# GpSimd: a chained elementwise operation on the second window set's preparation buffers, before the fast/fallback branch

A Trainium2 kernel in raw Bass, reviewed for correctness before it was run.

## The reference

~~~python
import numpy as np
import jax
import jax.numpy as jnp
def _softmax(x, axis=-1):
    return jax.nn.softmax(x, axis=axis)
def _gelu(x):
    return jax.nn.gelu(x, approximate=True)
def _silu(x):
    return jax.nn.silu(x)
def _sigmoid(x):
    return jax.nn.sigmoid(x)
def _layernorm(x, axis=-1, eps=1e-05):
    m = jnp.mean(x, axis=axis, keepdims=True)
    v = jnp.var(x, axis=axis, keepdims=True)
    return (x - m) / jnp.sqrt(v + eps)
def _scatter_add(tgt, idx, src, axis=0):
    return tgt.at[idx].add(src)
def _segment_sum(src, seg, n):
    return jax.ops.segment_sum(src, seg, n)
kernel_name = 'mk_gnn_resnorm_d1_gnn_r32_179265'
def setup_inputs(seed: int=0):
    np.random.seed(seed)
    _w = jnp.asarray
    def _rec_inputs():
        import jax
        import jax.numpy as jnp
        _gk = jax.random.key(seed)
        x = -0.0003713 + 1 * jax.random.normal(jax.random.fold_in(_gk, 1), (3125, 128), jnp.float32)
        src = jax.random.randint(jax.random.fold_in(_gk, 2), (50000,), 0, 3125, jnp.int32)
        dst = jax.random.randint(jax.random.fold_in(_gk, 3), (50000,), 0, 3125, jnp.int32)
        _o = jnp.argsort(dst, stable=True)
        src = src[_o]
        dst = dst[_o]
        return (x, src, dst)
    x, src, dst = _rec_inputs()
    def _L0_gnn_setup():
        import jax, jax.numpy as jnp
        import numpy as np
        N_NODES = 3125
        N_EDGES = 18750
        H = 128
        NUM_STEPS = 5
        key = jax.random.key(seed)
        ks = jax.random.split(key, 8)
        s = 0.05
        return {'x': jax.random.normal(ks[0], (N_NODES, H), dtype=jnp.float32), 'edge_index': jax.random.randint(ks[1], (2, N_EDGES), 0, N_NODES, dtype=jnp.int64), 'W_msg': jax.random.normal(ks[2], (H, H), dtype=jnp.float32) * s, 'b_msg': jax.random.normal(ks[3], (H,), dtype=jnp.float32) * s, 'W_ih': jax.random.normal(ks[4], (3 * H, H), dtype=jnp.float32) * s, 'W_hh': jax.random.normal(ks[5], (3 * H, H), dtype=jnp.float32) * s, 'b_ih': jax.random.normal(ks[6], (3 * H,), dtype=jnp.float32) * s, 'b_hh': jax.random.normal(ks[7], (3 * H,), dtype=jnp.float32) * s}
    _L0_gnn_all = _L0_gnn_setup()
    _L0_gnn_in = {k: v for k, v in _L0_gnn_all.items() if k in ('W_msg', 'b_msg', 'W_ih', 'W_hh', 'b_ih', 'b_hh')}
    del _L0_gnn_all
    return {'x': x, 'src': src, 'dst': dst, 'L0_gnn_W_msg': _L0_gnn_in['W_msg'], 'L0_gnn_b_msg': _L0_gnn_in['b_msg'], 'L0_gnn_W_ih': _L0_gnn_in['W_ih'], 'L0_gnn_W_hh': _L0_gnn_in['W_hh'], 'L0_gnn_b_ih': _L0_gnn_in['b_ih'], 'L0_gnn_b_hh': _L0_gnn_in['b_hh']}
def reference(x, src, dst, L0_gnn_W_msg, L0_gnn_b_msg, L0_gnn_W_ih, L0_gnn_W_hh, L0_gnn_b_ih, L0_gnn_b_hh):
    import jax
    import jax.numpy as jnp
    def _L0_gnn_ref(x, edge_index, W_msg, b_msg, W_ih, W_hh, b_ih, b_hh):
        import jax, jax.numpy as jnp
        import numpy as np
        N_NODES = 3125
        N_EDGES = 18750
        H = 128
        NUM_STEPS = 5
        num_nodes = x.shape[0]
        row, col = (edge_index[0], edge_index[1])
        def step(h, _):
            messages = h[col] @ W_msg.T + b_msg
            agg = jax.ops.segment_sum(messages, row, num_segments=num_nodes)
            gi = agg @ W_ih.T + b_ih
            gh = h @ W_hh.T + b_hh
            i_r, i_z, i_n = jnp.split(gi, 3, axis=-1)
            h_r, h_z, h_n = jnp.split(gh, 3, axis=-1)
            r = jax.nn.sigmoid(i_r + h_r)
            z = jax.nn.sigmoid(i_z + h_z)
            n = jnp.tanh(i_n + r * h_n)
            h_new = (1.0 - z) * n + z * h
            return (h_new, None)
        h, _ = jax.lax.scan(step, x, None, length=NUM_STEPS)
        return h
    edge_index = jnp.stack([src, dst])
    x = _layernorm(x + _L0_gnn_ref(x, edge_index, L0_gnn_W_msg, L0_gnn_b_msg, L0_gnn_W_ih, L0_gnn_W_hh, L0_gnn_b_ih, L0_gnn_b_hh), axis=-1)
    return x
_drawn_inputs = setup_inputs
def setup_inputs(seed=0):
    import zlib
    import numpy as np
    out = dict(_drawn_inputs(seed))
    spreads = {}
    factors = {}
    for name, (base, spread) in spreads.items():
        noise = np.random.default_rng([zlib.crc32(name.encode()), seed]).standard_normal(out[name].shape)
        drawn = base * np.exp(spread * noise) if base else spread * noise
        out[name] = jnp.asarray(drawn.astype(out[name].dtype))
    for name, factor in factors.items():
        out[name] = (out[name] * factor).astype(out[name].dtype)
    return out
~~~

## The kernel before

This version passed the check below.

Parts that the change does not touch are left out, as marked.

~~~python
from contextlib import ExitStack
import concourse.bass as bass
from concourse import mybir
ALU = mybir.AluOpType
ACT = mybir.ActivationFunctionType
F32 = mybir.dt.float32
F32R = mybir.dt.float32r
F16 = mybir.dt.float16
BF16 = mybir.dt.bfloat16
I32 = mybir.dt.int32
U16 = mybir.dt.uint16
P = 128
H = 128
STEPS = 5
EPS = 1e-5
ROUND = 1.5 * 2.0 ** 23
GROUP = 16
RANGES = P // GROUP
WIN = 384
CHUNKS = WIN // P
REPEAT = 128
BANKS = 8
BANK = 512
PAIR = 2
LAG = 2
COUNT_BANKS = (6, 7)
RING = 3
SLOTS = 4
MIXED_SLOTS = 5
LINE = 32
R_BANK, Z_BANK, IN_BANK, HN_BANK = 0, 1, 2, 7
AGG_BANKS = (4, 5)
MSG_BANKS = (3, 6)
MIXED_BANK = 6
LEGS = (("upper", 0), ("lower", 0), ("upper", 1), ("mixed", 3), ("upper", 2), ("lower", 1), ("lower", 2))
ORDER = (0, 1, 2, 3, 4, 5, 6, 12, 7, 8, 9, 10, 11)
EARLY = 8
def gnn_kernel(nc, x, src, dst, w_msg, b_msg, w_ih, w_hh, b_ih, b_hh, out):
    N = x.shape[0]
    E = src.shape[0]
    KT = -(-N // P)
    GT = P // GROUP
    TAIL = N - (KT - 1) * P
    GLAST = -(-TAIL // GROUP)
    KLAST = GLAST * GROUP
    NG = (KT - 1) * GT + GLAST
    SETS = 2
    GS = NG // SETS
    RB = NG * GROUP // RANGES
    HB = RB // 2
    NP = RANGES * RB
    WORDS = NP // 2
    DR = 125
    DW = E // DR
    UNITS = -(-KT // 2)
    RW = 2 * WORDS // len(LEGS)
    BLOCKS = WORDS // RW
    REST = WORDS - BLOCKS * RW
    assert GS * SETS == NG and NP == NG * GROUP and NP >= N and DR * DW == E and 2 * REST == RW <= BANK
    assert (KT - 1) % 2 == 0 and 2 * BLOCKS == COUNT_BANKS[0] and 2 * KLAST == P and WIN > 2 * REPEAT
    with ExitStack() as ctx:
        def sb(name, shape, dt):
            return ctx.enter_context(nc.sbuf_tensor(name, shape, dt))
        def sem(name):
            return ctx.enter_context(nc.semaphore(name))
        def lines(size):
            return -(-size // LINE) * LINE
        TILE = WORDS * 4
        AT_PARTS = KT * TILE
        AT_S = AT_PARTS + KT * 2 * H * 4
        STAGE = 2 * GT * HB * 4
        ARENA = lines(nc.sbuf_base)
# ... lines 73 to 82 left out
        A = at("A", [P, KT, WORDS], F32R, 0)
# ... lines 84 to 120 left out
        msg32_later = work("msg32_later", 4 * H).rearrange("p (s k h) -> p s k h", s=2, k=2)
        assert where[0] <= top[0]
        x_nodes = at("x_nodes", [P, KT, H], F32, 0)
        w_raw = at("w_raw", [P, 7, P], F32, KT * H * 4)
        edge_at = [lines(KT * H * 4 + 7 * P * 4)]
        def prep(name, n, dt):
            tensor = at(name, [P, n], dt, edge_at[0])
            edge_at[0] += lines(n * 4)
            return tensor[:, :]
        dst_rows = prep("dst_rows", DW, I32)
        below = prep("below", NG, F32)
        thr_row = prep("thr_row", NG, F32)
        row_of = prep("row_of", SETS * DW, I32).rearrange("p (s w) -> p s w", s=SETS)
        win_dst = prep("win_dst", SETS * WIN, I32).rearrange("p (s w) -> p s w", s=SETS)
        win_src = prep("win_src", SETS * WIN, I32).rearrange("p (s w) -> p s w", s=SETS)
        key = prep("key", SETS * WIN, F32).rearrange("p (s w) -> p s w", s=SETS)
        valid = prep("valid", SETS * WIN, F32).rearrange("p (s w) -> p s w", s=SETS)
        rng = prep("rng", SETS * WIN, F32).rearrange("p (s w) -> p s w", s=SETS)
        rowin = prep("rowin", SETS * WIN, F32).rearrange("p (s w) -> p s w", s=SETS)
        place_c, place_q, word_side = prep("place_c", WIN, I32), prep("place_q", WIN, I32), prep("word_side", WIN, F32)
        def gen(name, n, dt=F32):
            return prep(name, n, dt)
        g_msg = gen("g_msg", KT * H).rearrange("p (k h) -> p k h", k=KT)
        g_agg, g_iota, g_hot = gen("g_agg", NP), gen("g_iota", NP), gen("g_hot", NP)
        g_src, g_c, g_q = gen("g_src", DW, I32), gen("g_c", DW, I32), gen("g_q", DW, I32)
        g_row, g_last, g_edge, g_zero = gen("g_row", DW), gen("g_last", DW), gen("g_edge", H), gen("g_zero", P)
        g_index, g_idle = gen("g_index", 1, I32), gen("g_idle", 2)
        assert edge_at[0] <= (KT - 2) * TILE
        final = at("final", [P, KT, WORDS], F32, 0)
        y = final[:, :, 0:H]
        res = final[:, :, H:2 * H]
        stats = final[:, :, 2 * H:2 * H + 6]
        mv = final[:, :, 2 * H + 8:2 * H + 10]
        std = final[:, :, 2 * H + 10:2 * H + 11]
        rstd = final[:, :, 2 * H + 12:2 * H + 13]
        assert 2 * H + 13 <= RW
        arena = sb("arena", [P, (top[0] + ARENA - nc.sbuf_base + LINE) // 4], F32)
        hT = sb("hT", [P, NP], F32)
        ident = sb("ident", [P, P], F32)
        wT = sb("wT", [P, 7, P], F32)
        bmsg = sb("bmsg", [P, H], F32)
        small = sb("small", [P, 32], F32)
        assert arena is not None
        PS = ctx.enter_context(nc.psum_tensor("PS", [P, BANKS, BANK], F32))
        bih = small[:, 0:3]
        bhh = small[:, 3:6]
        brz = small[:, 6:8]
        ones = small[:, 8:9]
        thr_part = small[0:GS, 9:11]
        row_f = small[0:GS, 11:13]
        before = small[0:GS, 13:15]
        matched = small[0:GS, 15:17]
        start_f = small[0:GS, 17:19]
        first_dst = small[0:DR, 19:20]
        eps = small[:, 20:21]
        repeats = small[0:GS, 21:23]
        row_i = small[0:GS, 23:25].bitcast(I32)
        start_i = small[0:GS, 25:27].bitcast(I32)
        flag = small[0:1, 27:28].bitcast(I32)
        def span(flat, b):
            kind, i = LEGS[b]
            if kind == "mixed":
                return flat.rearrange("p (s w) -> p s w", s=2)[:, :, BLOCKS * RW:WORDS]
            lo = (WORDS if kind == "lower" else 0) + i * RW
            return flat[:, lo:lo + RW]
        def like(flat, b):
            return flat.rearrange("p (s w) -> p s w", s=2) if LEGS[b][0] == "mixed" else flat
        def leg_of(p):
            side, w = divmod(p, WORDS)
            return LEGS.index(("mixed", BLOCKS) if w >= BLOCKS * RW else (("upper", "lower")[side], w // RW))
        def updates_for(lo, hi):
            return 1 + max(leg_of(p) for p in range(lo, min(hi, NP)))
        dst_in, x_in, w_in, b_in = (sem(n) for n in ("dst_in", "x_in", "w_in", "b_in"))
        tail_zeroed, zeroed, consts_made = sem("tail_zeroed"), sem("zeroed"), sem("consts_made")
        prep_chain = sem("prep_chain")
        below_made, rows_counted, rows_set, rows_in = (sem(n) for n in ("below_made", "rows_counted", "rows_set", "rows_in"))
        starts_set, windows_in = sem("starts_set"), [sem("windows_in0"), sem("windows_in1")]
        keys_made, keys_turned, slots_kept, matched_made, matched_summed, flag_set = (
            sem(n) for n in ("keys_made", "keys_turned", "slots_kept", "matched_made", "matched_summed", "flag_set"))
        w_turned, w_kept, x_turned, x_kept = (sem(n) for n in ("w_turned", "w_kept", "x_turned", "x_kept"))
        hots_ready, counted, count_kept = sem("hots_ready"), sem("counted"), sem("count_kept")
        stored = [sem("stored0"), sem("stored1")]
        spread_made, spread_used, next_made, last_made, mixed_low, mixed_high, mixed_used = (
            sem(n) for n in ("spread_made", "spread_used", "next_made", "last_made", "mixed_low", "mixed_high", "mixed_used"))
        first_made, kept_by_act, kept_by_dve = (sem(n) for n in ("first_made", "kept_by_act", "kept_by_dve"))
        h_ready, msg_made, msg32_ready, high_ready, parts_ready = (
            sem(n) for n in ("h_ready", "msg_made", "msg32_ready", "high_ready", "parts_ready"))
        ring_made, ring_high, ring_used, doubled = (sem(n) for n in ("ring_made", "ring_high", "ring_used", "doubled"))
        agg_made, agg_kept, rz_made, n_made, rz_ready, n_half, pre_ready, cand_ready, d_made, zd_made = (
            sem(n) for n in ("agg_made", "agg_kept", "rz_made", "n_made", "rz_ready", "n_half", "pre_ready",
                             "cand_ready", "d_made", "zd_made"))
        y_zeroed, x2_in, out_turned, y_made, stats_made, quad_made, std_made, rstd_made, res_made, out_stored, tail_stored = (
            sem(n) for n in ("y_zeroed", "x2_in", "out_turned", "y_made", "stats_made", "quad_made", "std_made",
                             "rstd_made", "res_made", "out_stored", "tail_stored"))
        out_stored_too = sem("out_stored_too")
        gs_src_in, gs_idle, gs_consts, gs_rows, gs_msg_made, gs_msg_kept, gs_msg_stored = (
            sem(n) for n in ("gs_src_in", "gs_idle", "gs_consts", "gs_rows", "gs_msg_made", "gs_msg_kept", "gs_msg_stored"))
        gs_index, gs_edges_in, gs_hot, gs_used, gs_summed, gs_agg_kept = (
            sem(n) for n in ("gs_index", "gs_edges_in", "gs_hot", "gs_used", "gs_summed", "gs_agg_kept"))
        gs_gates_made, gs_rz_ready, gs_half, gs_pre_ready, gs_cand_ready, gs_d_made, gs_zd_made = (
            sem(n) for n in ("gs_gates_made", "gs_rz_ready", "gs_half", "gs_pre_ready", "gs_cand_ready", "gs_d_made",
                             "gs_zd_made"))
        messages = nc.dram_tensor("messages", (N, H), F32, kind="Internal").ap()
        MU = -(-KT // 4)
        def by_place(nodes, tiles):
            whole = nodes[0:(KT - 1) * P, :].rearrange("(k q c) h -> q c k h", q=GT, c=GROUP)
            pairs = [(whole[q], tiles[q:P:GT, 0:KT - 1, :]) for q in range(GT)]
            for q in range(-(-TAIL // GROUP)):
                n = min(GROUP, TAIL - q * GROUP)
                first_node = (KT - 1) * P + q * GROUP
                pairs.append((nodes[first_node:first_node + n, :], tiles[q:q + GLAST * (n - 1) + 1:GLAST, KT - 1, :]))
            return pairs
        dst_2d = dst.rearrange("(a b) -> a b", b=DW)
        src_2d = src.rearrange("(a b) -> a b", b=DW)
        MOVES = GT + -(-TAIL // GROUP)
        def width(u):
            return min(2, KT - 2 * u)
        def groups(k):
            return GT if k < KT - 1 else GLAST
        def stores(k):
            return 16 * RANGES * (k // 2 + 1)
        def unit_needs(i):
            u = ORDER[i]
            return updates_for(2 * P * u, 2 * P * (u + 1))
        IN_FIRST = {2: (0,), 4: (1, 2), 6: (3, 4)}
        AT_PIECE = {6: (8, 9), 7: (10,), 8: (11,), 9: (12,)}
        AT_PIECE_FIRST = {1: (5,), 2: (6,), 3: (7,), 6: (8, 9), 7: (10,), 8: (11,), 9: (12,)}
        def late_units(t):
            return range(5 if t == 1 else EARLY, UNITS)
        PIECES = UNITS
        EXPANDED = tuple(b for b in range(len(LEGS)) if LEGS[b][0] != "upper")
        def piece(t, b, e):
            return ((t - 1) * len(EXPANDED) + EXPANDED.index(b)) * PIECES + e
        def slot_free(t, b, e):
            order, e_before = divmod(piece(t, b, e) - SLOTS, PIECES)
            if e_before == PIECES - 1:
                return agg_made, order // len(EXPANDED) * len(LEGS) + EXPANDED[order % len(EXPANDED)] + 1
            return ring_used, order * (PIECES - 1) + e_before + 1
        def tiles_of(e):
            return slice(2 * ORDER[e], 2 * ORDER[e] + width(ORDER[e]))
        def piece_out(t, b, e, lo=0, hi=RW):
            return ring[:, piece(t, b, e) % SLOTS, 0:width(ORDER[e]), lo:hi]
        QUADS = -(-KT // 4)
        IN_LEG = {4: (0,), 6: (1, 2)}
        AFTER = (3, 6, 4, 5)
        TURNS = (0, 1, 2) + AFTER
        def quad(g):
            return range(4 * g, min(4 * g + 4, KT)), (KLAST if 4 * g == KT - 1 else P)
        RES_ORDER = tuple(k for g in TURNS for k in quad(g)[0])
        LEAVING = tuple(k for k in RES_ORDER[4:] if k < KT - 1)
        def leave(k):
            return out[k * P:(k + 1) * P, :].rearrange("(q c) h -> c q h", q=GT, c=GROUP), res[:, k, :]
        def msg32(t, i):
            buffer = msg32_first[:, :, :, :] if t == 0 else msg32_later
            return buffer[:, (t * UNITS + i) % 2, :, :]
        def msg_bank(t, i):
            return MSG_BANKS[(t * UNITS + i) % 2]
        block = ctx.enter_context(nc.Block())
        @block.sync
        def _(sp):
            sp.dma_start(dst_rows[0:DR, :], dst_2d).then_inc(dst_in, 16)
            sp.wait_ge(tail_zeroed, 1)
            for nodes, places in by_place(x, x_nodes):
                sp.dma_start(places, nodes).then_inc(x_in, 16)
            sp.wait_ge(flag_set, 1)
            fast = sp.value_load(flag, min_val=0, max_val=1)
            with sp.If(fast == 1):
                for k in range(KT - 1):
                    sp.wait_ge(count_kept, GT * (k + 1))
                    for r in range(RANGES):
                        sp.dma_start(A_words[:, k, r * HB:(r + 1) * HB],
                                     stage[r * GROUP:(r + 1) * GROUP, k % 2, :, :]).then_inc(stored[k % 2], 16)
                sp.wait_ge(count_kept, NG)
                sp.wait_ge(spread_used, (KT - LAG) * BLOCKS)
                for r in range(RANGES):
                    sp.dma_start(A_words[0:KLAST, KT - 1, r * HB:(r + 1) * HB],
                                 stage[r * GROUP:(r + 1) * GROUP, 0, 0:GLAST, :]).then_inc(stored[0], 16)
                sp.wait_ge(stored[0], stores(KT - 1))
                sp.dma_start(A_words[KLAST:P, KT - 1, :], A_words[0:KLAST, KT - 1, :]).then_inc(doubled, 16)
                sp.wait_ge(agg_made, (STEPS - 2) * len(LEGS) + 2)
                sp.wait_ge(y_zeroed, 1)
                for nodes, places in by_place(x, y):
                    sp.dma_start(places, nodes).then_inc(x2_in, 16)
            with sp.Else():
                sp.dma_start(g_src[0:DR, :], src_2d).then_inc(gs_src_in, 16)
                with sp.Fori(0, STEPS) as t:
                    sp.wait_ge(gs_msg_kept, t * MU + (MU + 1))
                    for nodes, places in by_place(messages, g_msg):
                        sp.dma_start(nodes, places).then_inc(gs_msg_stored, 16)
                sp.wait_ge(gs_msg_stored, 16 * MOVES * STEPS + 16)
                sp.wait_ge(gs_gates_made, STEPS * RANGES)
                sp.wait_ge(y_zeroed, 1)
                for nodes, places in by_place(x, y):
                    sp.dma_start(places, nodes).then_inc(x2_in, 16)
            tiles, _ = quad(0)
            sp.wait_ge(res_made, len(tiles))
            whole = out[0:len(tiles) * P, :].rearrange("(k q c) h -> q c k h", q=GT, c=GROUP)
            for q in range(GT):
                sp.dma_start(whole[q], res[q:P:GT, 0:len(tiles), :]).then_inc(out_stored, 16)
            for k in LEAVING[0::2]:
                sp.wait_ge(res_made, RES_ORDER.index(k) + 1)
                sp.dma_start(*leave(k)).then_inc(out_stored, 16)
            sp.wait_ge(out_stored, 16 * (GT + len(LEAVING[0::2])))
        @block.gpsimd
        def _(pool):
            nc.gpsimd.memset(x_nodes[:, KT - 1, :], 0.0).then_inc(tail_zeroed, 1)
            nc.gpsimd.iota(thr_row[0:DR, :], pattern=[[GROUP, NG]], base=0, channel_multiplier=0,
                           allow_small_or_imprecise_dtypes=True)
            nc.gpsimd.iota(thr_part, pattern=[[GROUP * GS, SETS]], base=0, channel_multiplier=GROUP,
                           allow_small_or_imprecise_dtypes=True)
            nc.gpsimd.memset(ones, 1.0).then_inc(consts_made, 1)
            nc.gpsimd.memset(ident[:, :], 0.0).then_inc(zeroed, 1)
            pool.wait_ge(zeroed, 1)
            nc.gpsimd.affine_select(out=ident[:, :], in_=ident[:, :], compare_op=ALU.not_equal, fill=1.0,
                                    base=0, pattern=[[-1, P]], channel_multiplier=1).then_inc(consts_made, 1)
            nc.gpsimd.iota(iota_row, pattern=[[1, RB]], base=0, channel_multiplier=0,
                           allow_small_or_imprecise_dtypes=True)
            nc.gpsimd.iota(iota_key.rearrange("p m c -> p (m c)"), pattern=[[1, P], [0, PAIR * CHUNKS]], base=1,
                           channel_multiplier=0, allow_small_or_imprecise_dtypes=True)
            nc.gpsimd.memset(eps, EPS).then_inc(consts_made, 1)
            pool.wait_ge(rows_set, 1)
            for s in range(SETS):
                nc.gpsimd.indirect_dma_start(
                    out=row_of[0:GS, s, :], out_offset=None, in_=dst_2d,
                    in_offset=bass.IndirectOffsetOnAxis(ap=row_i[:, s:s + 1], axis=0)).then_inc(rows_in, 16)
            pool.wait_ge(starts_set, 1)
            for s in range(SETS):
                for data, to in ((dst_2d, win_dst), (src_2d, win_src)):
                    nc.gpsimd.indirect_dma_start(
                        out=to[0:GS, s, :], out_offset=None, in_=data,
                        in_offset=bass.IndirectOffsetOnAxis(ap=start_i[:, s:s + 1], axis=1)).then_inc(windows_in[s], 16)
            pool.wait_ge(flag_set, 1)
            fast = pool.value_load(flag, min_val=0, max_val=1)
            with pool.If(fast == 1):
                pool.wait_ge(counted, NG)
                for k in range(KT - 1):
                    if k == KT - 2:
                        pool.wait_ge(stored[k % 2], stores(k))
                    if k >= MIXED_SLOTS:
                        pool.wait_ge(mixed_used, k - MIXED_SLOTS + 1)
                    nc.gpsimd.tensor_copy(mixed[:, k % MIXED_SLOTS, REST:RW], A_low[:, k, BLOCKS * RW:WORDS]).then_inc(mixed_low, 1)
                k = KT - 1
                pool.wait_ge(stored[0], stores(k))
                pool.wait_ge(mixed_used, k - MIXED_SLOTS + 1)
                nc.gpsimd.tensor_copy(mixed[0:KLAST, k % MIXED_SLOTS, REST:RW],
                                      A_low[0:KLAST, k, BLOCKS * RW:WORDS]).then_inc(mixed_low, 1)
                pool.wait_ge(n_made, len(LEGS))
                pool.wait_ge(doubled, 16)
                for t in range(1, STEPS):
                    for b in EXPANDED:
                        for e in range(PIECES):
                            if t == STEPS - 1 and LEGS[b][0] == "mixed" and e == SLOTS:
                                pool.wait_ge(agg_made, (STEPS - 2) * len(LEGS) + 2)
                                nc.gpsimd.memset(y[:, KT - 1, :], 0.0).then_inc(y_zeroed, 1)
                            if piece(t, b, e) >= SLOTS:
                                pool.wait_ge(*slot_free(t, b, e))
                            lo = LEGS[b][1] * RW
                            if LEGS[b][0] == "mixed":
                                nc.gpsimd.tensor_copy(piece_out(t, b, e, REST, RW), A_low[:, tiles_of(e), lo:WORDS]).then_inc(ring_made, 1)
                            else:
                                nc.gpsimd.tensor_copy(piece_out(t, b, e), A_low[:, tiles_of(e), lo:lo + RW]).then_inc(ring_made, 1)
            with pool.Else():
                nc.gpsimd.iota(g_iota, pattern=[[1, NP]], base=0, channel_multiplier=0,
                               allow_small_or_imprecise_dtypes=True)
                nc.gpsimd.memset(g_zero, 0.0).then_inc(gs_consts, 1)
                def hold_wait(n):
                    pool.wait_ge(gs_idle, n)
                    nc.gpsimd.tensor_tensor(g_idle[:, 1:2], g_idle[:, 0:1], g_idle[:, 0:1], ALU.add).then_inc(gs_idle, 1)
                nc.gpsimd.memset(g_idle[:, 0:1], 0.0).then_inc(gs_idle, 1)
                with pool.Fori(0, STEPS) as t:
                    pool.wait_ge(gs_msg_stored, t * (16 * MOVES) + (16 * MOVES + 16))
                    hold_wait(t * (DW + 1) + 1)
                    with pool.Fori(0, DW) as e:
                        pool.wait_ge(gs_index, t * DW + (e + 1))
                        hold_wait(t * (DW + 1) + (e + 2))
                        nc.gpsimd.indirect_dma_start(
                            out=g_edge[0:DR, :], out_offset=None, in_=messages,
                            in_offset=bass.IndirectOffsetOnAxis(ap=g_index[0:DR, :], axis=0)).then_inc(gs_edges_in, 16)
                pool.wait_ge(gs_edges_in, 16 * DW * STEPS)
                pool.wait_ge(gs_gates_made, STEPS * RANGES)
                nc.gpsimd.memset(y[:, KT - 1, :], 0.0).then_inc(y_zeroed, 1)
            pool.wait_ge(res_made, RES_ORDER.index(KT - 1) + 1)
            for nodes, places in by_place(out, res)[GT:]:
                pool.dma_start(nodes, places).then_inc(tail_stored, 16)
            pool.wait_ge(tail_stored, 16 * (MOVES - GT))
        @block.tensor
        def _(pe):
            def message(t, i):
                u = ORDER[i]
                n_before = t * UNITS + i
                if t > 0:
                    pe.wait_ge(h_ready, (t - 1) * len(LEGS) + unit_needs(i))
                if n_before >= 2:
                    pe.wait_ge(msg32_ready, n_before - 1)
                for k in range(2 * u, 2 * u + width(u)):
                    for side in range(2 if k == KT - 1 else 1):
                        n = KLAST if k == KT - 1 else P
                        mm = pe.matmul(PS[side * n:(side + 1) * n, msg_bank(t, i), k % 2 * H:(k % 2 + 1) * H],
                                       hT[:, k * P:k * P + n], wT[:, 6, :], start=True, stop=True)
                mm.then_inc(msg_made, 1)
            def turn_back(g):
                tiles, n = quad(g)
                place = TURNS.index(g)
                if place >= 2:
                    pe.wait_ge(y_made, place - 1)
                for k in tiles:
                    mm = pe.transpose(PS[0:n, MSG_BANKS[place % 2], (k % 4) * P:(k % 4 + 1) * P],
                                      hT[:, k * P:k * P + n], ident[:, :])
                mm.then_inc(out_turned, 1)
            pe.wait_ge(consts_made, 1)
            pe.wait_ge(below_made, 1)
            for s in range(SETS):
                mm = pe.matmul(PS[0:GS, 0, s:s + 1], below[0:DR, s * GS:(s + 1) * GS], ones[0:DR, :],
                               start=True, stop=True)
            mm.then_inc(rows_counted, 1)
            pe.wait_ge(consts_made, 3)
            pe.wait_ge(w_in, 48)
            for g in range(7):
                mm = pe.transpose(PS[:, 6 + g // 4, (g % 4) * P:(g % 4 + 1) * P], w_raw[:, g, :], ident[:, :])
            mm.then_inc(w_turned, 1)
            pe.wait_ge(x_in, 16 * MOVES)
            for k in range(KT):
                b = k // 4
                if k % 4 == 0 and b >= 2:
                    pe.wait_ge(x_kept, b - 1)
                n = KLAST if k == KT - 1 else P
                mm = pe.transpose(PS[:, 4 + b % 2, (k % 4) * P:(k % 4) * P + n], x_nodes[0:n, k, :], ident[0:n, 0:n])
# ... lines 448 to 453 left out
            for s in range(SETS):
                pe.wait_ge(keys_made, s + 1)
                for a, t in enumerate((key, rowin)):
                    for c in range(CHUNKS):
                        mm = pe.transpose(PS[:, (0, 1, 4, 5)[2 * s + a], c * GS:(c + 1) * GS],
# ... lines 459 to 782 left out
        def _(dve):
            order = [0]
            def link(ins):
                order[0] += 1
                ins.then_inc(prep_chain, 1)
                dve.wait_ge(prep_chain, order[0])
            dve.wait_ge(dst_in, 16)
# ... lines 790 to 836 left out
            def norm(quads):
# ... lines 838 to 842 left out
                for g in quads:
                    tiles, n = quad(g)
                    dve.wait_ge(rstd_made, TURNS.index(g) + 1)
                    for k in tiles:
                        nc.vector.tensor_scalar(res[0:n, k, :], y[0:n, k, :], mv[0:n, k, 0:1], rstd[0:n, k, 0:1],
                                                ALU.subtract, ALU.mult).then_inc(res_made, 1)
            dve.wait_ge(consts_made, 1)
            nc.vector.tensor_scalar(below[0:DR, :], thr_row[0:DR, :], first_dst, None, ALU.is_gt).then_inc(below_made, 1)
# ... lines 851 to 856 left out
            for s in range(SETS):
                last = nc.vector.tensor_scalar(key[0:GS, :, :].rearrange("p s w -> p (s w)")[:, 0:DW], row_of[0:GS, s, :],
                                               thr_part[:, s:s + 1], 0.0, ALU.is_lt, ALU.add,
                                               accum_out=before[:, s:s + 1])
                link(last)
            link(nc.vector.scalar_tensor_tensor(out=start_f, in0=row_f, scalar=float(DW), in1=before,
                                                op0=ALU.mult, op1=ALU.add))
            nc.vector.tensor_scalar(start_i, start_f, float(E - WIN), None, ALU.min).then_inc(starts_set, 1)
            for s in range(SETS):
                v2 = rng[0:GS, s, :]
                d, r, k, v, a, w = (t[0:GS, s, :] for t in (win_dst, win_src, key, valid, rng, rowin))
                r2, r3, side = place_c[0:GS, :], place_q[0:GS, :], word_side[0:GS, :]
                dve.wait_ge(windows_in[s], 32)
                link(nc.vector.tensor_scalar(k, d, thr_part[:, s:s + 1], None, ALU.subtract))
                link(nc.vector.tensor_scalar(v, k, 0.0, None, ALU.is_ge))
                link(nc.vector.scalar_tensor_tensor(out=v, in0=k, scalar=float(GROUP), in1=v, op0=ALU.is_lt,
                                                    op1=ALU.mult, accum_out=matched[:, s:s + 1]))
                link(nc.vector.tensor_scalar(r2, r, GROUP - 1, None, ALU.bitwise_and))
                link(nc.vector.tensor_scalar(r3, r, 4, GT - 1, ALU.logical_shift_right, ALU.bitwise_and))
                link(nc.vector.scalar_tensor_tensor(out=w, in0=r2, scalar=float(GT - 1), in1=r, op0=ALU.mult, op1=ALU.add))
                link(nc.vector.scalar_tensor_tensor(out=w, in0=r3, scalar=-float(GROUP - 1), in1=w, op0=ALU.mult,
                                                    op1=ALU.add))
                link(nc.vector.scalar_tensor_tensor(out=v2, in0=r, scalar=float((KT - 1) * P), in1=r2, op0=ALU.is_ge,
                                                    op1=ALU.mult))
                link(nc.vector.scalar_tensor_tensor(out=w, in0=v2, scalar=-float(GT - GLAST), in1=w, op0=ALU.mult,
                                                    op1=ALU.add))
                link(nc.vector.tensor_scalar(side, w, float(WORDS), None, ALU.is_ge))
                link(nc.vector.scalar_tensor_tensor(out=w, in0=side, scalar=-float(WORDS), in1=w, op0=ALU.mult, op1=ALU.add))
                link(nc.vector.tensor_scalar(a, w, -(HB - 1) / 2, 1.0 / HB, ALU.add, ALU.mult))
                link(nc.vector.tensor_scalar(a, a, ROUND, None, ALU.add))
                link(nc.vector.tensor_scalar(a, a, ROUND, None, ALU.subtract))
                link(nc.vector.scalar_tensor_tensor(out=w, in0=a, scalar=-float(HB), in1=w, op0=ALU.mult, op1=ALU.add))
                link(nc.vector.scalar_tensor_tensor(out=w, in0=side, scalar=float(HB), in1=w, op0=ALU.mult, op1=ALU.add))
                link(nc.vector.scalar_tensor_tensor(out=k, in0=a, scalar=float(GROUP), in1=k, op0=ALU.mult, op1=ALU.add))
                last = nc.vector.scalar_tensor_tensor(out=k, in0=k, scalar=1.0, in1=v, op0=ALU.add, op1=ALU.mult)
                last.then_inc(keys_made, 1)
                dve.wait_ge(keys_made, s + 1)
            for s in range(SETS):
                link(nc.vector.scalar_tensor_tensor(out=rng[0:GS, s, 0:WIN - REPEAT], in0=win_dst[0:GS, s, REPEAT:WIN],
                                                    scalar=0.0, in1=win_dst[0:GS, s, 0:WIN - REPEAT], op0=ALU.add,
                                                    op1=ALU.is_equal, accum_out=repeats[:, s:s + 1]))
            nc.vector.tensor_tensor(matched, matched, repeats, ALU.subtract).then_inc(matched_made, 1)
# ... lines 899 to 907 left out
            with dve.If(fast == 1):
# ... lines 909 to 943 left out
                def before_tanh(t, b):
# ... lines 945 to 949 left out
                    nc.vector.scalar_tensor_tensor(out=pre_n, in0=PS[:, HN_BANK, 0:RW], scalar=bhh[:, 2:3], in1=gate_r,
                                                   op0=ALU.add, op1=ALU.mult).then_inc(n_half, 1)
                    dve.wait_ge(n_half, done + 1)
                    nc.vector.tensor_tensor(pre_n, PS[:, IN_BANK, 0:RW], pre_n, ALU.add).then_inc(pre_ready, 1)
# ... lines 954 to 956 left out
                def times_z(t, b):
                    done = t * len(LEGS) + b
                    dve.wait_ge(d_made, done + 1)
                    nc.vector.tensor_tensor(diff, gate_z[done % 2], diff, ALU.mult).then_inc(zd_made, 1)
                def new_h(t, b):
                    dve.wait_ge(zd_made, t * len(LEGS) + b + 1)
# ... lines 963 to 1020 left out
            with dve.Else():
# ... lines 1022 to 1026 left out
                nc.vector.scalar_tensor_tensor(out=g_row[0:DR, :], in0=g_c[0:DR, :], scalar=float(GT - 1),
                                               in1=g_src[0:DR, :], op0=ALU.mult, op1=ALU.add).then_inc(gs_rows, 1)
                dve.wait_ge(gs_rows, 2)
                nc.vector.scalar_tensor_tensor(out=g_row[0:DR, :], in0=g_q[0:DR, :], scalar=-float(GROUP - 1),
                                               in1=g_row[0:DR, :], op0=ALU.mult, op1=ALU.add).then_inc(gs_rows, 1)
                nc.vector.scalar_tensor_tensor(out=g_last[0:DR, :], in0=g_src[0:DR, :], scalar=float((KT - 1) * P),
                                               in1=g_c[0:DR, :], op0=ALU.is_ge, op1=ALU.mult).then_inc(gs_rows, 1)
                dve.wait_ge(gs_rows, 4)
                nc.vector.scalar_tensor_tensor(out=g_row[0:DR, :], in0=g_last[0:DR, :], scalar=-float(GT - GLAST),
                                               in1=g_row[0:DR, :], op0=ALU.mult, op1=ALU.add).then_inc(gs_rows, 1)
                dve.wait_ge(gs_rows, 5)
                dve.wait_ge(gs_consts, 1)
# ... lines 1039 to 1041 left out
                with dve.Fori(0, STEPS) as t:
# ... lines 1043 to 1057 left out
                    for b in range(RANGES):
# ... lines 1059 to 1061 left out
                        nc.vector.scalar_tensor_tensor(out=pre_n[:, 0:RB], in0=PS[:, 4, 0:RB], scalar=bhh[:, 2:3], in1=gate_r[:, 0:RB],
                                                       op0=ALU.add, op1=ALU.mult).then_inc(gs_half, 1)
                        dve.wait_ge(gs_half, c + (b + 1))
                        nc.vector.tensor_tensor(pre_n[:, 0:RB], PS[:, 5, 0:RB], pre_n[:, 0:RB], ALU.add).then_inc(gs_pre_ready, 1)
                        dve.wait_ge(gs_cand_ready, c + (b + 1))
                        nc.vector.tensor_tensor(diff[:, 0:RB], hb, cand[:, 0:RB], ALU.subtract).then_inc(gs_d_made, 1)
                        dve.wait_ge(gs_d_made, c + (b + 1))
                        nc.vector.tensor_tensor(diff[:, 0:RB], gate_z[0][:, 0:RB], diff[:, 0:RB], ALU.mult).then_inc(gs_zd_made, 1)
                        dve.wait_ge(gs_zd_made, c + (b + 1))
                        nc.vector.tensor_tensor(hb, cand[:, 0:RB], diff[:, 0:RB], ALU.add).then_inc(h_ready, 1)
# ... lines 1072 to 1074 left out
_INS = ['x', 'src', 'dst', 'L0_gnn_W_msg', 'L0_gnn_b_msg', 'L0_gnn_W_ih', 'L0_gnn_W_hh', 'L0_gnn_b_ih', 'L0_gnn_b_hh']
def kernel(**inputs):
# ... lines 1077 to 1082 left out
    for name in _INS:
        a = _np.ascontiguousarray(inputs[name])
        arrays[f"in_{name}"] = a
        args.append(nc.dram_tensor(f"in_{name}", a.shape, _mybir.dt.from_np(a.dtype), kind="ExternalInput").ap())
    args.append(nc.dram_tensor("out", inputs['x'].shape, _mybir.dt.float32, kind="ExternalOutput").ap())
# ... lines 1088 to 1091 left out
~~~

## The change

The change gives the GpSimd engine a share of the index preparation for the second window set. Once the windows have landed and the Vector engine has made both sets of keys, GpSimd compares `rowin` against the half width 1568 and writes a 0-or-128 value into `valid`, whose earlier contents are no longer needed. A new semaphore, `ptest`, and a helper, `plink`, chain such operations as `link` does on the Vector engine. The rest of the pipeline is left as it was.

~~~diff
--- before.py
+++ after.py
@@ -212,8 +212,9 @@
         y_zeroed, x2_in, out_turned, y_made, stats_made, quad_made, std_made, rstd_made, res_made, out_stored, tail_stored = (
             sem(n) for n in ("y_zeroed", "x2_in", "out_turned", "y_made", "stats_made", "quad_made", "std_made",
                              "rstd_made", "res_made", "out_stored", "tail_stored"))
         out_stored_too = sem("out_stored_too")
+        ptest = sem("ptest")
         gs_src_in, gs_idle, gs_consts, gs_rows, gs_msg_made, gs_msg_kept, gs_msg_stored = (
             sem(n) for n in ("gs_src_in", "gs_idle", "gs_consts", "gs_rows", "gs_msg_made", "gs_msg_kept", "gs_msg_stored"))
         gs_index, gs_edges_in, gs_hot, gs_used, gs_summed, gs_agg_kept = (
             sem(n) for n in ("gs_index", "gs_edges_in", "gs_hot", "gs_used", "gs_summed", "gs_agg_kept"))
@@ -348,8 +349,18 @@
                 for data, to in ((dst_2d, win_dst), (src_2d, win_src)):
                     nc.gpsimd.indirect_dma_start(
                         out=to[0:GS, s, :], out_offset=None, in_=data,
                         in_offset=bass.IndirectOffsetOnAxis(ap=start_i[:, s:s + 1], axis=1)).then_inc(windows_in[s], 16)
+            d, r, k, v, a, w = (t[0:GS, 1, :] for t in (win_dst, win_src, key, valid, rng, rowin))
+            r2, r3 = place_c[0:GS, :], place_q[0:GS, :]
+            pool.wait_ge(windows_in[1], 32)
+            pool.wait_ge(keys_made, 2)
+            n = [0]
+            def plink(ins):
+                n[0] += 1
+                ins.then_inc(ptest, 1)
+                pool.wait_ge(ptest, n[0])
+            plink(nc.gpsimd.tensor_scalar(v, w, 1568.0, 128.0, ALU.is_ge, ALU.mult))
             pool.wait_ge(flag_set, 1)
             fast = pool.value_load(flag, min_val=0, max_val=1)
             with pool.If(fast == 1):
                 pool.wait_ge(counted, NG)
~~~

## The check

The check is the build for the chip, then a run in the instruction-level simulator with its race detector on. The run must end, and the outputs must be finite and agree with the reference within bounds. The ways it can end:

A. it passes
B. a data race: two accesses to the same memory (SBUF, PSUM or DRAM) that nothing orders, a PSUM bank conflict among them
C. a semaphore race: a wait that different increments can meet, or an increment or clear that is not ordered with a wait and can change what the wait sees
D. deadlock or hang: instructions wait on each other for ever, whether the build finds the cycle, the simulator stops, or the run times out
E. NaN or inf turns up in an output or on the way
F. wrong values: finite, but they differ from the reference by more than the check allows
G. a read of memory that was never written or still holds another tile's data, or an access out of bounds
H. the build refuses the kernel: no space, an operand or instruction that the hardware rules do not allow, or a check of the builder such as low-precision accumulation
I. the chip stops the program with an error

## The review, before the run

The change adds one instruction, `nc.gpsimd.tensor_scalar(v, w, 1568.0, 128.0, ALU.is_ge, ALU.mult)`. Here `w` is `rowin[0:98, 1, :]` and `v` is `valid[0:98, 1, :]`.

**Inputs, checked.** `pool.wait_ge(windows_in[1], 32)` matches the two DMAs of 16 on that semaphore. `keys_made` rises once per set and ends at 2, so `pool.wait_ge(keys_made, 2)` can be met. The Vector chain waits after every `link`, and the last instruction of set 1 raises `keys_made`. The final write of `w` and the last Vector use of `v` are therefore complete. Both operands hold written values on the 98 partitions.

**Concurrent readers, checked.** PE transposes `key` and `rowin`, which is read against read. The later Vector `repeats` instructions use `rng` and `win_dst`, not `valid`. No later reader of `valid` appears in the lines shown, so the new value does not reach the output.

**Semaphores, checked.** `ptest` has one producer and one waiter, both on GpSimd, with one increment and a wait for 1. No wait in the Vector chain depends on GpSimd passing this point, so there is no cycle. The unused names `d, r, k, a, r2, r3` touch no memory.

**Reuse of the arena.** `valid` and `rowin` are not private memory. `prep` places them with `at(...)` inside the range of `A`, which starts at offset 0. The assertion `edge_at[0] <= (KT - 2) * TILE` says so.

- With N = 3125, KT is 25, NG is 196, HB is 196 and WORDS is 1568. TILE is then 6272 bytes.
- `edge_at` starts at 12800 + 3584 = 16384. Adding 1600, 800, 800, 3200 and three blocks of 3072 puts `valid` at 32000.
- Set 1 of `valid` spans bytes 33536 to 35072, inside tile 5 of `A` (31360 to 37632).
- `rowin` starts at 38144, and its set 1 spans 39680 to 41216, inside tile 6 (37632 to 43904).

SP overwrites those tiles in the fast branch with `sp.dma_start(A_words[:, k, r * HB:(r + 1) * HB], ...)`. In tile 5 the overlap falls in words 544 to 928, and in tile 6 in words 512 to 896. Ranges r = 2, 3 and 4 cover both. The destination has all partitions, so the 98 are included.

**What orders the two.** SP waits on `flag_set` and then on `count_kept` up to `GT * (k + 1)`, that is 48 and 56. The old users of these buffers reach that point through `keys_made`, the PE transposes and the matched count.

The new instruction raises only `ptest`, and only GpSimd waits on `ptest`. GpSimd's next increment in the fast branch is `mixed_low`. It comes after `pool.wait_ge(counted, NG)`, when all 196 groups have been counted.

`stage` has two tile slots (`k % 2`), so tiles 5 and 6 should be stored well before that. `mixed_low` cannot be what releases their stores. GpSimd's own wait on `flag_set` orders GpSimd after the Vector engine; it puts nothing after GpSimd.

The GpSimd write of `valid` is therefore unordered with the DMA write into `A[:, 5, :]`. The GpSimd read of `rowin` is unordered with the DMA write into `A[:, 6, :]`. In time the GpSimd instruction probably finishes long before those stores, so the numbers would come out right. A detector that follows semaphores still sees no path.

**Branch taken.** Sixteen nodes receive about 256 edges, well under WIN = 384, and no node nears REPEAT = 128 edges. The fast branch should run.

**Build.** The operation is fp32 SBUF to SBUF with two immediates and no PSUM operand. A refusal of a comparison on GpSimd is possible, but nothing shown points to one.

**Least trust:** `plink(nc.gpsimd.tensor_scalar(v, w, ...))` against the `A_words` stores for k = 5 and 6. The remaining ways to pass are a detector that judges by simulated time, or an ordering edge in the left-out lines. The whole GpSimd block is visible and offers no such edge.

Chances: A 0.19, B 0.66, C 0.02, D 0.02, E 0.01, F 0.01, G 0.01, H 0.07, I 0.01.

Forecast: B

## The result

The version failed with a data race.

~~~text
RaceCondition: Single-core race (core 0)
WRITE(A_49) without proper synchronization with prior op WRITE(valid_82) which is Pool instruction #21, but this WRITE is only synchronized with Pool instructions through #14. The current op is SDMA packets on HWDGE queue of SP (qSPDynamicHW) engines 0,1,2,3,4,5,6,7,8,9,10,11,12,13,14,15 (#55 on engine 0).
Prior Instruction I-481 :  PL TensorScalarPtr wait:S[keys_made]>=2 out=[dt.float32@valid_82_set+384:[[768, 98], [1, 384]]] in=[dt.float32@rowin_84_set+384:[[768, 98], [1, 384]], 1568, 128] op0=AluOpType.is_ge reverse0=False op1=AluOpType.mult reverse1=False apply_transpose=False is_tensor_scalar_addr=False is_scalar_tensor_tensor=False is_tensor_tensor_scan=False negate_second_output=False  update:S[ptest]++1
Current Instruction I-179 :  SP DMACopy out=[dt.float32@A_49_set+8232:[[39200, 128], [1, 1], [1, 196]]] in=[dt.float32@stage_51_set+101920:[[3136, 16], [196, 8], [1, 196]]] queue=qSPDynamicHW mode=Copy oob_is_err=True cce_op=AluOpType.bypass single_packet=False ant_dge_precooked=False  update:S[stored1]+=16
~~~

## Why

The fault is one instruction without a completion path to the later owner of its memory: `plink(nc.gpsimd.tensor_scalar(v, w, 1568.0, 128.0, ALU.is_ge, ALU.mult))`. Here `v` is `valid[0:GS, 1, :]`. `valid` is a `prep` buffer, placed by `at(name, [P, n], dt, edge_at[0])` over the range where `A` starts at offset 0.

The printed sizes place it. `edge_at` starts at 12800 + 3584 = 16384. Then `dst_rows` takes 1600 bytes, `below` and `thr_row` 800 each, `row_of` 3200, and `win_dst`, `win_src` and `key` 3072 each. `valid` begins at 32000, and its set 1 covers bytes 33536 to 35072.

The tool's current instruction writes `A_49_set+8232` with rows of 39200 words. Since 39200 is KT × WORDS = 25 × 1568, and 8232 = 5 × 1568 + 2 × 196, this is the store `A_words[:, k, r * HB:(r + 1) * HB]` with k = 5 and r = 2. The source agrees: 101920 = 32 × 3136 + 1568, which is partition 32 and slot 1 of `stage`. So does the update of `stored1`.

That store covers bytes 32928 to 33712 of each partition. It shares bytes 33536 to 33712, 44 words, with set 1 of `valid`. It writes all 128 partitions, so it includes the 98 that GpSimd wrote.

SP reaches this store through `sp.wait_ge(flag_set, 1)` and `sp.wait_ge(count_kept, GT * (k + 1))`, which is 48 here. In the printed code the new instruction raises only `ptest`, and only GpSimd waits on `ptest`. GpSimd then waits on `flag_set` itself, which places GpSimd after the engine that raises it (in lines left out) and places nothing after GpSimd.

The tool says the same in its own terms: the write to `valid_82` is Pool instruction #21, while SP's store is ordered only after Pool instructions through #14. Which instruction #14 is, the message does not say.

The wait `pool.wait_ge(keys_made, 2)` orders the new instruction after the earlier Vector work. That is the other side of the hazard, and it works. What is missing is the order from GpSimd to the buffer's next owner.

The same instruction reads `rowin`, set 1, at bytes 39680 to 41216. These lie in tile 6 of `A`, which the k = 6 stores overwrite. By the same reasoning that pair is unordered too; the tool stopped at the first race, so this one was not reported.

No repair is shown. Two are available:

- Remove the new instruction with its two waits. No printed line reads `valid` afterwards, and without the added lines the kernel is the earlier version, which passed.
- Keep it, and put `sp.wait_ge(ptest, 1)` at the head of SP's fast branch, before the `for k in range(KT - 1)` loop (not run). For SP's stores this would be a real cure, not a silencing. `ptest` is raised when the instruction completes, so both its write of `valid` and its read of `rowin` would precede every store. It adds no visible cycle, because GpSimd reaches the instruction without needing any of those stores. If more links were added, the count would have to be the last one.

The semaphore's declaration, the unused names `d, r, k, a, r2, r3` and the constants 1568.0 and 128.0 have nothing to do with the fault.

The evidence does not settle whether another engine, in lines left out, also touches these bytes without order. Nor does it show whether the outputs would have been right, since the run stopped at the race.

## On a chip

The hazard is real: the Trainium skill's page "Trainium Architecture — The Big Picture" says the engines run in parallel and are ordered only by semaphores, so a late GpSimd write could overwrite words of `A` that the DMA had already stored. By the code, the k = 5 stores come only after 48 groups have been counted and kept, while the GpSimd instruction covers just 384 elements per partition, so the wrong order looks unlikely. No timing or chip run is shown.

## The review in hindsight

The review chose B and named both the instruction and the stores that the tool then reported. The deciding step was to treat `valid` as shared memory: it summed the `prep` sizes, put set 1 at bytes 33536 to 35072 "inside tile 5 of `A`", and found that the stores with r = 2, 3 and 4 overlap it. The tool's offset 8232 decodes to k = 5, r = 2, the first of these.

The second step was to follow the increment outward: "The new instruction raises only `ptest`, and only GpSimd waits on `ptest`." It then asked whether a later GpSimd increment could carry the order, and rejected `mixed_low` because GpSimd waits for all 196 counts before raising it. The tool's "only synchronized with Pool instructions through #14" against #21 bears that out.

It kept open that the detector might judge by simulated time, and the run closed that. Its claim about `rowin` and tile 6 follows from the same arithmetic, but the run did not reach it.

## What to carry to other kernels

When an instruction is added on another engine, check two orders: that it starts after its inputs are ready and after the earlier uses of every buffer it writes are complete, and that the next owner of every buffer it reads or writes waits for it. A semaphore waited on only by the engine that raises it does not by itself give another engine the second order; a later increment of that engine, made after that wait, on which the next owner's path depends, does. Where buffers share an arena, work out the byte ranges and look for the later tensor laid over them; an unused result does not make the write harmless.
